# A change to a kernel

A Trainium2 kernel in Tile for eight cores. Each change is traced through the code before it is run; then its result is given, and at the end why.

## The reference

~~~python
import numpy as np
import jax
import jax.numpy as jnp
def _softmax(x, axis=-1):
    return jax.nn.softmax(x, axis=axis)
def _gelu(x):
    return jax.nn.gelu(x, approximate=True)
def _silu(x):
    return jax.nn.silu(x)
def _sigmoid(x):
    return jax.nn.sigmoid(x)
def _layernorm(x, axis=-1, eps=1e-05):
    m = jnp.mean(x, axis=axis, keepdims=True)
    v = jnp.var(x, axis=axis, keepdims=True)
    return (x - m) / jnp.sqrt(v + eps)
def _scatter_add(tgt, idx, src, axis=0):
    return tgt.at[idx].add(src)
def _segment_sum(src, seg, n):
    return jax.ops.segment_sum(src, seg, n)
kernel_name = 'mk_xattn_ffn_d1_seqx_r8_0d5e2b'
def setup_float32(seed: int=0):
    np.random.seed(seed)
    _w = jnp.asarray
    def _rec_inputs():
        import jax
        import jax.numpy as jnp
        _rk = jax.random.key(0)
        x = -7.109e-05 + 0.9999 * jax.random.normal(jax.random.fold_in(_rk, 1), (4, 256, 256), jnp.float32)
        _lenS = 256 - jax.random.randint(jax.random.fold_in(_rk, 7), (4,), 0, max(1, 256 // 4) + 1, jnp.int32)
        _lenS2 = 256 - jax.random.randint(jax.random.fold_in(_rk, 8), (4,), 0, max(1, 256 // 4) + 1, jnp.int32)
        _ctx_512P = jax.random.normal(jax.random.fold_in(_rk, 11), (4, 16, 64), jnp.float32)
        _ctx_512c = jax.random.dirichlet(jax.random.fold_in(_rk, 511), 0.3 * jnp.ones((16,), jnp.float32), (4, 256))
        _ctx_512t = jnp.einsum('bsk,bkd->bsd', _ctx_512c, _ctx_512P)
        _ctx_512t = _ctx_512t * jax.lax.rsqrt(jnp.mean(jnp.square(_ctx_512t)) + 1e-12) * 0.953939
        ctx_512 = 2.81802e-05 + 1.00001 * (_ctx_512t + 0.3 * jax.random.normal(jax.random.fold_in(_rk, 611), (4, 256, 64), jnp.float32))
        return (x, ctx_512)
    x, ctx_512 = _rec_inputs()
    def _L0_xattn_setup():
        import jax, jax.numpy as jnp
        import numpy as np
        EPS = 1e-06
        IMAGE_DIMS = 256
        key = jax.random.key(0)
        k1, k2, k3 = jax.random.split(key, 3)
        B, I, J, D = (16, 256, 256, 64)
        p = jax.random.normal(k1, (B, I, J), dtype=jnp.float32)
        k_v = jax.random.normal(k2, (B, J, D), dtype=jnp.float32)
        W_k = jax.random.normal(k3, (D, D), dtype=jnp.float32) * (1.0 / np.sqrt(D))
        b_k = jnp.zeros((D,), dtype=jnp.float32)
        ln_gamma = jnp.ones((J,), dtype=jnp.float32)
        ln_beta = jnp.zeros((J,), dtype=jnp.float32)
        return {'p': p, 'k_v': k_v, 'W_k': W_k, 'b_k': b_k, 'ln_gamma': ln_gamma, 'ln_beta': ln_beta}
    _L0_xattn_all = _L0_xattn_setup()
    _L0_xattn_in = {k: v for k, v in _L0_xattn_all.items() if k in ('W_k', 'b_k', 'ln_gamma', 'ln_beta')}
    del _L0_xattn_all
    def _L0_ffn_setup():
        import jax, jax.numpy as jnp
        import numpy as np
        B, S, H = (1, 64, 256)
        I = 192
        E = 32
        K = 4
        SCALE = 1.8
        key = jax.random.key(0)
        ks = jax.random.split(key, 9)
        init = lambda k, shape: jax.random.normal(k, shape, jnp.float32) * (1.0 / np.sqrt(shape[-1]))
        return {'x': jax.random.normal(ks[0], (B, S, H), jnp.float32), 'router_w': init(ks[1], (E, H)), 'router_b': jnp.zeros((E,), jnp.float32), 'gate_w': init(ks[2], (E, I, H)), 'up_w': init(ks[3], (E, I, H)), 'down_w': init(ks[4], (E, H, I)), 'shared_gate_w': init(ks[5], (I, H)), 'shared_up_w': init(ks[6], (I, H)), 'shared_down_w': init(ks[7], (H, I))}
    _L0_ffn_all = _L0_ffn_setup()
    _L0_ffn_in = {k: v for k, v in _L0_ffn_all.items() if k in ('router_w', 'router_b', 'gate_w', 'up_w', 'down_w', 'shared_gate_w', 'shared_up_w', 'shared_down_w')}
    del _L0_ffn_all
    return {'x': x, 'ctx_512': ctx_512, 'L0_xattn_W_k': _L0_xattn_in['W_k'], 'L0_xattn_b_k': _L0_xattn_in['b_k'], 'L0_xattn_ln_gamma': _L0_xattn_in['ln_gamma'], 'L0_xattn_ln_beta': _L0_xattn_in['ln_beta'], 'L0_ffn_router_w': _L0_ffn_in['router_w'], 'L0_ffn_router_b': _L0_ffn_in['router_b'], 'L0_ffn_gate_w': _L0_ffn_in['gate_w'], 'L0_ffn_up_w': _L0_ffn_in['up_w'], 'L0_ffn_down_w': _L0_ffn_in['down_w'], 'L0_ffn_shared_gate_w': _L0_ffn_in['shared_gate_w'], 'L0_ffn_shared_up_w': _L0_ffn_in['shared_up_w'], 'L0_ffn_shared_down_w': _L0_ffn_in['shared_down_w']}
def reference_float32(x, ctx_512, L0_xattn_W_k, L0_xattn_b_k, L0_xattn_ln_gamma, L0_xattn_ln_beta, L0_ffn_router_w, L0_ffn_router_b, L0_ffn_gate_w, L0_ffn_up_w, L0_ffn_down_w, L0_ffn_shared_gate_w, L0_ffn_shared_up_w, L0_ffn_shared_down_w):
    import jax
    import jax.numpy as jnp
    def _L0_xattn_ref(p, k_v, W_k, b_k, ln_gamma, ln_beta):
        import jax, jax.numpy as jnp
        import numpy as np
        EPS = 1e-06
        IMAGE_DIMS = 256
        kv = k_v @ W_k.T + b_k
        out = jnp.einsum('bij,bjd->bid', p, kv)
        scale = IMAGE_DIMS ** (-0.5)
        sim = jnp.einsum('bid,bjd->bij', out, kv) * scale
        mu = jnp.mean(sim, axis=-1, keepdims=True)
        var = jnp.var(sim, axis=-1, keepdims=True)
        sim = (sim - mu) * jax.lax.rsqrt(var + EPS) * ln_gamma + ln_beta
        attn = jax.nn.softmax(sim, axis=-1)
        return attn
    def _L0_ffn_ref(x, router_w, router_b, gate_w, up_w, down_w, shared_gate_w, shared_up_w, shared_down_w):
        import jax, jax.numpy as jnp
        import numpy as np
        B, S, H = (1, 64, 256)
        I = 192
        E = 32
        K = 4
        SCALE = 1.8
        b, s, h = x.shape
        xf = x.reshape(-1, h).astype(jnp.float32)
        logits = xf @ router_w.T + router_b
        top_vals, top_idx = jax.lax.top_k(logits, K)
        rw = jax.nn.softmax(top_vals, axis=-1) * SCALE
        combine = jnp.einsum('tke,tk->te', jax.nn.one_hot(top_idx, E, dtype=xf.dtype), rw)
        g = jax.nn.silu(jnp.einsum('th,eih->tei', xf, gate_w))
        u = jnp.einsum('th,eih->tei', xf, up_w)
        routed = jnp.einsum('tei,ehi,te->th', g * u, down_w, combine)
        sg = jax.nn.silu(xf @ shared_gate_w.T)
        su = xf @ shared_up_w.T
        shared = sg * su @ shared_down_w.T
        return (routed + shared).reshape(b, s, h)
    x = x + _L0_xattn_ref(_layernorm(x, axis=-1), ctx_512, L0_xattn_W_k, L0_xattn_b_k, L0_xattn_ln_gamma, L0_xattn_ln_beta)
    x = x + _L0_ffn_ref(_layernorm(x, axis=-1), L0_ffn_router_w, L0_ffn_router_b, L0_ffn_gate_w, L0_ffn_up_w, L0_ffn_down_w, L0_ffn_shared_gate_w, L0_ffn_shared_up_w, L0_ffn_shared_down_w)
    return x
_drawn_inputs = setup_float32
def setup_float32(seed=0):
    import zlib
    import numpy as np
    out = dict(_drawn_inputs(seed))
    spreads = {'L0_xattn_b_k': (0.0, 0.8),
     'L0_xattn_ln_gamma': (1.0, 0.6),
     'L0_xattn_ln_beta': (0.0, 0.8),
     'L0_ffn_router_b': (0.0, 0.1)}
    factors = {'L0_xattn_W_k': 4.379}
    for name, (base, spread) in spreads.items():
        noise = np.random.default_rng([zlib.crc32(name.encode()), seed]).standard_normal(out[name].shape)
        drawn = base * np.exp(spread * noise) if base else spread * noise
        out[name] = jnp.asarray(drawn.astype(out[name].dtype))
    for name, factor in factors.items():
        out[name] = (out[name] * factor).astype(out[name].dtype)
    return out
def setup_inputs():
    return {k: jnp.asarray(v).astype(jnp.bfloat16) for k, v in setup_float32(0).items()}
def reference(**inputs):
    out = reference_float32(**{k: v.astype(jnp.float32) for k, v in inputs.items()})
    return jax.tree.map(lambda v: v.astype(jnp.bfloat16), out)
~~~

## The kernel

This version passes the check below.

~~~python
from concourse import mybir
import concourse.bass as bass
from concourse import replica_groups as rg
F32 = mybir.dt.float32
BF16 = mybir.dt.bfloat16
U32 = mybir.dt.uint32
ACT = mybir.ActivationFunctionType
ALU = mybir.AluOpType
AX = mybir.AxisListType
CAP = 40
N = 8 * CAP
def input_shard_spec():
    return {
        "x": (("core_a", "core_b"), "hbm", None),
        "ctx_512": (("core_a", "core_b"), None, None),
    }
def kernel(tc, ins, outs):
    nc = tc.nc
    with (
        tc.sbuf_pool(name="sb", bufs=1) as sb,
        tc.psum_pool(name="ps", bufs=1) as pp,
        tc.psum_pool(name="pa", bufs=1) as pa,
        tc.manual_schedule(),
    ):
        body(tc, nc, ins, outs, sb, pp, pa)
def body(tc, nc, ins, outs, sb, pp, pa):
    V, S, G, T = nc.vector, nc.scalar, nc.gpsimd, nc.tensor
    def bank(k, dtype=F32):
        return pp.tile([128, 512 if dtype == F32 else 1024], dtype, name=f"b{k}", tag=f"b{k}")
    def tile(name, shape, dtype=BF16):
        return sb.tile(shape, dtype, name=name)
    send = [tile(f"send{j}", [128, 8, 2, CAP]) for j in range(4)]
    recv = [tile(f"recv{j}", [128, 8, 2, CAP]) for j in range(4)]
    send0 = [tile(f"send0{c}", [128, 8, CAP]) for c in range(2)]
    recv0 = [tile(f"recv0{c}", [128, 8, CAP]) for c in range(2)]
    rs = [tile(f"rs{j}", [128, 2, 256]) for j in range(4)]
    qs = [tile(f"qs{j}", [128, 2, 256]) for j in range(4)]
    rt = [tile(f"rt{j}", [128, 256]) for j in range(2)]
    qt = [tile(f"qt{j}", [128, 256]) for j in range(2)]
    fin = tile("fin", [128, 256])
    every = tile("every", [128, 8, 256])
    x = tile("x", [128, 256])
    ctx = tile("ctx", [128, 2, 128])
    wk = tile("wk", [128, 128])
    rw = tile("rw", [32, 256])
    gam = tile("gam", [128, 256])
    bet = tile("bet", [128, 256])
    rb = tile("rb", [128, 32])
    n0 = tile("n0", [128, 4, 256])
    n1 = tile("n1", [128, 4, 256])
    n2 = tile("n2", [128, 4, 256])
    nd = tile("nd", [128, 2, 4, 192])
    ndt = tile("ndt", [128, 2, 4, 64])
    s0 = tile("s0", [128, 256])
    s1 = tile("s1", [128, 256])
    s2 = tile("s2", [128, 256])
    sd = tile("sd", [128, 2, 192])
    idle = tile("idle", [128, 384])
    act_t = [tile(f"at{j}", [128, 2 * N]) for j in range(2)]
    act_m = [tile(f"am{j}", [128, 384]) for j in range(2)]
    sat = tile("sat", [128, 128])
    rhl = tile("rhl", [128, 256])
    cen = tile("cen", [128, 2, 256])
    ident = tile("ident", [128, 128])
    upper = tile("upper", [128, 128])
    slot = tile("slot", [128, CAP, 8])
    ctxc = tile("ctxc", [128, 2, 128])
    ones = tile("ones", [128, 32])
    ncap = tile("ncap", [32, 1], F32)
    over = tile("over", [32, 32], F32)
    flag = tile("flag", [32, 1], F32)
    V.memset(idle[:].bitcast(U32), 0)
    V.memset(wk[:].bitcast(U32), 0)
    pid = nc.sync.partition_id()
    S.dma_start(out=ctx[:, :, 0:64], in_=ins["ctx_512"][0].rearrange("(c p) d -> p c d", p=128))
    S.dma_start(out=x[:], in_=ins["x"][0])
    S.dma_start(out=wk[0:64, 0:64], in_=ins["L0_xattn_W_k"][:, :])
    S.preload_act_table_set("natural_log_exp_and_others")
    es = bass.ds(pid * 4, 4)
    gw, uw, dw = ins["L0_ffn_gate_w"], ins["L0_ffn_up_w"], ins["L0_ffn_down_w"]
    nc.sync.dma_start(out=n0[:], in_=gw[es, 0:128, :].rearrange("e i h -> i e h"))
    nc.sync.dma_start(out=gam[:], in_=ins["L0_xattn_ln_gamma"][:].unsqueeze(0).to_broadcast([128, 256]))
    nc.sync.dma_start(out=rw[:], in_=ins["L0_ffn_router_w"][:, :])
    nc.sync.dma_start(out=n1[:], in_=uw[es, 0:128, :].rearrange("e i h -> i e h"))
    nc.sync.dma_start(out=n2[0:64], in_=gw[es, 128:192, :].rearrange("e i h -> i e h"))
    nc.sync.dma_start(out=n2[64:128], in_=uw[es, 128:192, :].rearrange("e i h -> i e h"))
    nc.sync.dma_start(out=bet[:], in_=ins["L0_xattn_ln_beta"][:].unsqueeze(0).to_broadcast([128, 256]))
    nc.sync.dma_start(out=rb[:], in_=ins["L0_ffn_router_b"][:].unsqueeze(0).to_broadcast([128, 32]))
    sgw, suw, sdw = ins["L0_ffn_shared_gate_w"], ins["L0_ffn_shared_up_w"], ins["L0_ffn_shared_down_w"]
    for c in range(2):
        nc.sync.dma_start(out=nd[:, c], in_=dw[es, c * 128 : (c + 1) * 128, :].rearrange("e p i -> p e i"))
    nc.sync.dma_start(out=s0[:], in_=sgw[0:128, :])
    nc.sync.dma_start(out=s1[:], in_=suw[0:128, :])
    nc.sync.dma_start(out=s2[0:64], in_=sgw[128:192, :])
    nc.sync.dma_start(out=s2[64:128], in_=suw[128:192, :])
    nc.sync.dma_start(out=sd[:], in_=sdw[:, :].rearrange("(c p) i -> p c i", p=128))
    V.memset(cen[:], -1.0 / 256)
    V.memset(ctx[:, :, 64:128], 0.0)
    V.memset(ident[:].bitcast(U32), 0)
    V.memset(upper[:], 1.0)
    V.memset(ctxc[:].bitcast(U32), 0)
    G.affine_select(
        out=cen[:], in_=cen[:], compare_op=ALU.not_equal, fill=255.0 / 256, base=0,
        pattern=[[128, 2], [-1, 256]], channel_multiplier=1,
    )
    G.affine_select(
        out=ident[:], in_=ident[:], compare_op=ALU.not_equal, fill=1.0, base=0,
        pattern=[[-1, 128]], channel_multiplier=1,
    )
    V.memset(rhl[64:128].bitcast(U32), 0)
    for j in range(2):
        V.memset(act_t[j][:].bitcast(U32), 0)
    V.memset(sat[:].bitcast(U32), 0)
    V.memset(ones[:], 1.0)
    V.memset(ncap[:], -float(CAP))
    V.memset(act_m[0][:, N:384], 0.0)
    V.memset(act_m[1][:, 0:64], 0.0)
    G.memset(every[:, 1:8, :].bitcast(U32), 0)
    coll = tc.collective(
        replica_groups=[list(range(8))],
        shared_outs=[t[:] for t in recv0 + recv[1:] + qs + qt] + [every[:]],
        sems=14,
    )
    with coll as cc:
        sems = list(cc.sems)
        G.affine_select(
            out=upper[:], in_=upper[:], compare_op=ALU.is_gt, fill=0.0, base=0,
            pattern=[[1, 128]], channel_multiplier=-1,
        )
        G.iota(
            slot[:], pattern=[[1, CAP], [0, 8]], base=1, channel_multiplier=0, allow_small_or_imprecise_dtypes=True
        )
        wps = [pa.tile([128, 512], F32, name="acc", tag="acc")]
        def warm(n, cols=128):
            for _ in range(n):
                T.matmul(wps[0][:, 0:cols], lhsT=idle[:, 0:128], rhs=idle[:, 0:cols], start=True, stop=True,
                         skip_group_check=True)
        warm(5, 384)
        ps_t = bank(0)
        for c in range(2):
            T.matmul(ps_t[:, 0:256], lhsT=ctx[:, c, :], rhs=cen[:, c, :], start=c == 0, stop=c == 1)
        ps_c = bank(1)
        for o in range(2):
            for c in range(2):
                T.matmul(
                    ps_c[:, o * 64 : o * 64 + 64], lhsT=cen[:, c, o * 128 : (o + 1) * 128],
                    rhs=ctx[:, c, 0:64], start=c == 0, stop=c == 1,
                )
        ps_x = bank(2, BF16)
        for c in range(2):
            T.transpose(ps_x[:, c * 128 : (c + 1) * 128], x[:, c * 128 : (c + 1) * 128], ident[:])
        ps_g = bank(3)
        T.matmul(ps_g[:, 0:128], lhsT=wk[:], rhs=wk[:], start=True, stop=True)
        warm(2)
        st = tile("st", [128, 6], F32)
        mv = tile("mv", [128, 2], F32)
        eps = tile("eps", [128, 1], F32)
        v0 = tile("v0", [128, 1], F32)
        m2 = tile("m2", [128, 1], F32)
        xc = tile("xc", [128, 256], F32)
        rst = tile("rst", [32, 6], F32)
        rmv = tile("rmv", [32, 2], F32)
        rwc = tile("rwc", [32, 256], F32)
        ctxT = tile("ctxT", [128, 256])
        gm = tile("gm", [128, 128])
        xT = tile("xT", [128, 2, 128])
        V.bn_stats(out=st[:], in_=x[:])
        S.copy(out=ctxT[:], in_=ps_t[:, 0:256])
        V.tensor_copy(out=ctxc[:, :, 0:64], in_=ps_c[:, 0:128].rearrange("p (o d) -> p o d", o=2))
        V.tensor_copy(out=xT[:], in_=ps_x[:, 0:256].rearrange("p (c t) -> p c t", c=2))
        S.copy(out=gm[:], in_=ps_g[:, 0:128])
        ps_a = bank(4)
        for c in range(2):
            T.matmul(ps_a[:, 0:128], lhsT=ctxc[:, c, :], rhs=xT[:, c, :], start=c == 0, stop=c == 1)
        ps_h = [bank(5), bank(6)]
        for k in range(2):
            T.matmul(ps_h[k][:, 0:256], lhsT=gm[:], rhs=ctxT[:], start=True, stop=True)
        hT = [tile(f"hT{k}", [128, 256]) for k in range(2)]
        xa = tile("xa", [128, 128])
        V.tensor_copy(out=xa[:], in_=ps_a[:, 0:128])
        V.bn_aggr(out=mv[:], in_=st[:])
        S.copy(out=hT[0][:], in_=ps_h[0][:, 0:256])
        V.scalar_tensor_tensor(
            out=hT[1][:], in0=ps_h[1][:, 0:256], scalar=16.0, in1=gam[:], op0=ALU.mult, op1=ALU.mult
        )
        warm(2)
        ps_s = [bank(0), bank(1)]
        for k in range(2):
            T.matmul(ps_s[k][:, 0:256], lhsT=xa[:], rhs=hT[k][:], start=True, stop=True)
        V.bn_stats(out=rst[:], in_=rw[:])
        V.bn_aggr(out=rmv[:], in_=rst[:])
        V.tensor_scalar(out=rwc[:], in0=rw[:], scalar1=rmv[:, 0:1], scalar2=16.0, op0=ALU.subtract, op1=ALU.mult)
        V.tensor_copy(out=rhl[0:32], in_=rwc[:])
        G.tensor_scalar(out=eps[:], in0=mv[:, 1:2], scalar1=1e-5, scalar2=256.0 * 256.0 * 1e-6, op0=ALU.add, op1=ALU.mult)
        G.tensor_scalar(
            out=v0[:], in0=mv[:, 1:2], scalar1=256.0, scalar2=256.0 * 1e-5 + 1.0 / 256, op0=ALU.mult, op1=ALU.add
        )
        G.tensor_scalar(out=m2[:], in0=mv[:, 0:1], scalar1=1.0 / 256, scalar2=None, op0=ALU.add)
        sq = tile("sq", [128, 256])
        ss = tile("ss", [128, 2], F32)
        lv = tile("lv", [128, 2], F32)
        rstd = tile("rstd", [128, 2], F32)
        S.activation(out=sq[:], in_=ps_s[0][:, 0:256], func=ACT.Square, accum_out=ss[:, 0:1])
        S.activation(out=lv[:, 0:1], in_=ss[:, 0:1], func=ACT.Ln, bias=eps[:], scale=1.0)
        S.activation(out=rstd[:, 0:1], in_=lv[:, 0:1], func=ACT.Exp, scale=-0.5)
        G.tensor_scalar(out=xc[:], in0=x[:], scalar1=m2[:], scalar2=None, op0=ALU.subtract)
        G.tensor_tensor(out=rhl[32:64], in0=rwc[:], in1=rhl[0:32], op=ALU.subtract)
        guT = [[tile(f"guT{j}{c}", [128, 384]) for c in range(2)] for j in range(4)]
        sguT = [tile(f"sguT{c}", [128, 384]) for c in range(2)]
        def gate_up_t(ps, srcs):
            for m, src in enumerate(srcs):
                for c in range(2):
                    o = (c * 3 + m) * 128
                    T.transpose(ps[:, o : o + 128], src[:, c * 128 : (c + 1) * 128], ident[:])
        def gate_up_copy(copy, dst, ps, cs=(0, 1)):
            for c in cs:
                copy(out=dst[c][:], in_=ps[:, c * 384 : (c + 1) * 384])
        pgu = {}
        def expert_w(j, ps):
            pgu[j] = ps
            gate_up_t(pgu[j], [n[:, j, :] for n in (n0, n1, n2)])
        expert_w(0, bank(2, BF16))
        gate_up_copy(S.copy, guT[0], pgu[0])
        expert_w(1, bank(4, BF16))
        expert_w(2, bank(5, BF16))
        warm(2)
        ps_r = bank(3, BF16)
        for c in range(2):
            T.transpose(ps_r[:, c * 128 : (c + 1) * 128], rhl[:, c * 128 : (c + 1) * 128], ident[:])
        warm(2)
        lg = tile("lg", [128, 256], F32)
        V.scalar_tensor_tensor(
            out=lg[:], in0=ps_s[1][:, 0:256], scalar=rstd[:, 0:1], in1=bet[:], op0=ALU.mult, op1=ALU.add
        )
        nmax = tile("nmax", [128, 1], F32)
        V.tensor_reduce(out=nmax[:], in_=lg[:], axis=AX.X, op=ALU.max, negate=True)
        ex = tile("ex", [128, 256])
        es_ = tile("esum", [128, 1], F32)
        S.activation(out=ex[:], in_=lg[:], func=ACT.Exp, bias=nmax[:], scale=1.0, accum_out=es_[:])
        rT = tile("rT", [128, 2, 64])
        V.tensor_copy(
            out=rT[:], in_=ps_r[:, 0:256].rearrange("p (c k) -> p c k", c=2)[:, :, 0:64]
        )
        gate_up_copy(V.tensor_copy, guT[1], pgu[1], (0,))
        ps_l = bank(6)
        for c in range(2):
            for k in range(2):
                T.matmul(
                    ps_l[:, 0:32], lhsT=xT[:, c, :], rhs=rT[:, c, k * 32 : (k + 1) * 32],
                    start=c + k == 0, stop=c + k == 2,
                )
        lx = tile("lx", [128, 32], F32)
        rsum = tile("rsum", [128, 1], F32)
        ps_e = bank(0, BF16)
        for c in range(2):
            T.transpose(ps_e[:, c * 128 : (c + 1) * 128], ex[:, c * 128 : (c + 1) * 128], ident[:])
        dT = [tile("dT0", [128, 4, 256]), tile("dT1", [128, 2, 256])]
        sdT = tile("sdT", [128, 2, 256])
        def down_t(ps, k, j):
            for c in range(2):
                T.transpose(ps[:, k * 256 + c * 128 : k * 256 + c * 128 + 128], nd[:, c, j, 0:128], ident[:])
        warm(6)
        S.activation(out=sq[:], in_=ex[:], func=ACT.Square, accum_out=ss[:, 1:2])
        eT = tile("eT", [128, 2, 128])
        S.copy(out=eT[:], in_=ps_e[:, 0:256].rearrange("p (c t) -> p c t", c=2))
        sx = tile("sx", [128, 1], F32)
        t1 = tile("t1", [128, 1], F32)
        y = tile("y", [128, 256], F32)
        V.reciprocal(out=rsum[:], in_=es_[:])
        V.scalar_tensor_tensor(
            out=lg[:], in0=ex[:], scalar=2.0, in1=xc[:], op0=ALU.mult, op1=ALU.mult, accum_out=sx[:]
        )
        G.tensor_scalar(out=y[:], in0=ex[:], scalar1=rsum[:], scalar2=None, op0=ALU.mult)
        G.tensor_tensor(out=y[:], in0=y[:], in1=xc[:], op=ALU.add)
        V.scalar_tensor_tensor(out=t1[:], in0=ss[:, 1:2], scalar=rsum[:], in1=sx[:], op0=ALU.mult, op1=ALU.add)
        V.tensor_copy(out=lx[:], in_=ps_l[:, 0:32])
        gate_up_copy(V.tensor_copy, guT[1], pgu[1], (1,))
        S.activation(out=lv[:, 1:2], in_=t1[:], func=ACT.Ln, bias=v0[:], scale=rsum[:])
        S.activation(out=rstd[:, 1:2], in_=lv[:, 1:2], func=ACT.Exp, scale=-0.5)
        S.preload_act_table(ACT.Silu)
        ps_la = bank(1)
        for c in range(2):
            for k in range(2):
                T.matmul(
                    ps_la[:, 0:32], lhsT=eT[:, c, :], rhs=rT[:, c, k * 32 : (k + 1) * 32],
                    start=c + k == 0, stop=c + k == 2,
                )
        expert_w(3, pa.tile([128, 1024], BF16, name="acc", tag="acc"))
        psd = bank(2, BF16)
        for j in range(2):
            down_t(psd, j, j)
        psd1 = bank(3, BF16)
        for j in range(2):
            down_t(psd1, j, 2 + j)
        sgps = bank(4, BF16)
        gate_up_t(sgps, [s0, s1, s2])
        l1 = tile("l1", [128, 32], F32)
        lo = tile("lo", [128, 36], F32)
        m4 = tile("m4", [128, 8], F32)
        NEG = -1.0e30
        G.memset(lo[:, 32:36], NEG)
        G.memset(m4[:], NEG)
        V.scalar_tensor_tensor(out=l1[:], in0=ps_la[:, 0:32], scalar=rsum[:], in1=lx[:], op0=ALU.mult, op1=ALU.add)
        V.scalar_tensor_tensor(
            out=lo[:, 0:32], in0=l1[:], scalar=rstd[:, 1:2], in1=rb[:], op0=ALU.mult, op1=ALU.add
        )
        xn = tile("xn", [128, 256])
        G.tensor_scalar(out=xn[:], in0=y[:], scalar1=rstd[:, 1:2], scalar2=16.0, op0=ALU.mult, op1=ALU.mult)
        m8 = tile("m8", [128, 8], F32)
        V.max(out=m8[:], in_=lo[:, 0:32])
        left = tile("left", [128, 36], F32)
        top = tile("top", [128, 32], F32)
        nh = tile("nh", [128, 1], F32)
        th = tile("th", [128, 2, 32], F32)
        ws = tile("ws", [128, 1], F32)
        cw = tile("cw", [128, 4, 8])
        G.tensor_scalar(out=nh[:], in0=m8[:, 0:1], scalar1=-0.5, scalar2=None, op0=ALU.mult)
        G.tensor_copy(out=m4[:, 0:4], in_=m8[:, 0:4])
        G.tensor_copy(out=ndt[:], in_=nd[:, :, :, 128:192])
        mask = tile("mask", [128, 32])
        V.tensor_scalar(out=mask[:], in0=lo[:, 0:32], scalar1=m8[:, 3:4], scalar2=None, op0=ALU.is_ge)
        gate_up_copy(V.tensor_copy, guT[2], pgu[2], (1,))
        ps_p = bank(0)
        T.matmul(ps_p[:, 0:32], lhsT=upper[:], rhs=mask[:], start=True, stop=True)
        ps_o = bank(1)
        T.matmul(ps_o[0:32, 0:32], lhsT=ones[:], rhs=mask[:], start=True, stop=True)
        for m in range(2):
            for c in range(2):
                o = 512 + m * 256 + c * 128
                T.transpose(psd1[:, o : o + 128], sd[:, c, m * 64 : m * 64 + 128], ident[:])
        for c in range(2):
            T.transpose(sgps[:, 768 + c * 128 : 896 + c * 128], xn[:, c * 128 : (c + 1) * 128], ident[:])
        q = tile("q", [128, 4, 8])
        V.scalar_tensor_tensor(
            out=q[:].rearrange("p j d -> p d j"), in0=ps_p[:, 0:32].rearrange("p (d j) -> p d j", j=4), scalar=1.0,
            in1=mask[:].rearrange("p (d j) -> p d j", j=4), op0=ALU.add, op1=ALU.mult,
        )
        S.activation(out=over[:], in_=ps_o[0:32, 0:32], func=ACT.Relu, bias=ncap[:], scale=1.0, accum_out=flag[:])
        gate_up_copy(S.copy, guT[2], pgu[2], (0,))
        pm = tile("pm", [128, 4, CAP, 8])
        gps = {}
        def onehot(e, j):
            e.tensor_tensor(
                out=pm[:, j], in0=slot[:], in1=q[:, j, :].unsqueeze(1).to_broadcast([128, CAP, 8]), op=ALU.is_equal
            )
        def gather(j):
            gps[j] = [bank(k) for k in ((6, 1), (0, 5))[j % 2]]
            for c in range(2):
                T.matmul(
                    gps[j][c][:, 0:N], lhsT=xn[:, c * 128 : (c + 1) * 128],
                    rhs=pm[:, j].rearrange("p s d -> p (s d)"), start=True, stop=True,
                )
        def collect(j, second=V.tensor_copy):
            for c, copy in ((0, S.copy), (1, second)):
                to = send[j][:, :, c, :] if j else send0[c][:]
                copy(out=to.rearrange("p d s -> p s d"), in_=gps[j][c][:, 0:N].rearrange("p (s d) -> p s d", d=8))
                if j == 0:
                    inc = cc.remote_dma_broadcast_einops(
                        recv0[c][:], send0[c][:], remote_sem=sems[13 * c], rearrange="R p S f -> S p R f"
                    )
                    cc.wait_inc(sems[13 * c], inc, acquire=[recv0[c][:]])
            if j == 0:
                return
            inc = cc.remote_dma_broadcast_einops(
                recv[j][:].rearrange("p r c s -> p r (c s)"), send[j][:].rearrange("p r c s -> p r (c s)"),
                remote_sem=sems[j], rearrange="R p S f -> S p R f",
            )
            cc.wait_inc(sems[j], inc, acquire=[recv[j][:]])
        onehot(V, 0)
        gather(0)
        onehot(V, 1)
        gather(1)
        for j in range(2):
            for c in range(2):
                T.transpose(
                    psd[:, 512 + j * 256 + c * 128 : 640 + j * 256 + c * 128],
                    ndt[:, c, 2 * j : 2 * j + 2, :].rearrange("p j i -> p (j i)"), ident[:],
                )
        onehot(V, 2)
        V.match_replace(out=left[:], in_to_replace=m4[:], in_values=lo[:], imm_value=NEG)
        collect(0)
        gather(2)
        onehot(V, 3)
        collect(1)
        gather(3)
        collect(2)
        collect(3)
        V.tensor_tensor(out=top[:], in0=left[:, 0:32], in1=lo[:, 0:32], op=ALU.not_equal)
        S.copy(out=dT[0][:, 0:2, :], in_=psd[:, 0:512].rearrange("p (j h) -> p j h", j=2))
        V.tensor_copy(out=dT[0][:, 2:4, :], in_=psd[:, 512:1024].rearrange("p (j h) -> p j h", j=2))
        pw = tile("pw", [128, 4, 32, 8])
        pwt = tile("pwt", [128, 4, 8, 8])
        def weigh(j):
            b = 8 * (j % 2)
            G.tensor_tensor(
                out=pw[:, j], in0=pm[:, j, b : b + 32], in1=cw[:, j, :].unsqueeze(1).to_broadcast([128, 32, 8]),
                op=ALU.mult,
            )
            b = 32 - 32 * (j % 2)
            G.tensor_tensor(
                out=pwt[:, j], in0=pm[:, j, b : b + 8], in1=cw[:, j, :].unsqueeze(1).to_broadcast([128, 8, 8]),
                op=ALU.mult,
            )
        up = {}
        def expert_up(j):
            up[j] = {}
            for m, k in zip((2, 0, 1), ((6, 1, 0), (5, 2, 1), (0, 5, 2), (6, 5, 0))[j]):
                up[j][m] = bank(k)
            order = [(m, c) for m in (2, 0, 1) for c in range(2)]
            if j == 0:
                order[1:3] = [(0, 0), (2, 1)]
            for m, c in order:
                T.matmul(
                    up[j][m][:, 0:N], lhsT=guT[j][c][:, m * 128 : (m + 1) * 128],
                    rhs=recv[j][:, :, c, :] if j else recv0[c][:], start=c == 0, stop=c == 1,
                )
        def expert_act(j):
            g = sb.tile([128, N], BF16, name="g", bufs=2)
            gt = sb.tile([128, N], BF16, name="gt", bufs=2)
            S.activation(out=gt[64:128], in_=up[j][2][0:64, 0:N], func=ACT.Silu)
            S.activation(out=g[:], in_=up[j][0][:, 0:N], func=ACT.Silu)
            b = 64 * (j % 2)
            def mult(out, gate, up_):
                V.tensor_tensor(
                    out=out.rearrange("p (s o) -> p s o", o=8), in0=gate.rearrange("p (o s) -> p s o", o=8),
                    in1=up_.rearrange("p (o s) -> p s o", o=8), op=ALU.mult,
                )
            mult(act_t[j // 2][b : b + 64, j % 2 * N : j % 2 * N + N], gt[64:128], up[j][2][64:128, 0:N])
            if j == 1:
                V.reciprocal(out=th[:, 1, :], in_=th[:, 1, :])
                V.scalar_tensor_tensor(
                    out=top[:], in0=th[:, 0, :], scalar=1.0, in1=th[:, 1, :], op0=ALU.mult, op1=ALU.mult,
                    accum_out=ws[:],
                )
            mult(act_m[j % 2][:, b : b + N], g[:], up[j][1][:, 0:N])
            if j == 1:
                V.reciprocal(out=ws[:], in_=ws[:])
        pos, pts = {}, {}
        def expert_down(j):
            if j < 3:
                po = bank((6, 1, 2)[j])
                po = [po[:, 0:256], po[:, 256:512]]
            else:
                po = [bank(k)[:, 0:256] for k in (3, 4)]
            odd = j % 2
            if not odd:
                pts[j // 2] = acc[:, 256:512]
            pt = pts[j // 2]
            main, tail = dT[j // 2][:, odd, :], dT[0][:, 2 + j // 2, :]
            if odd:
                T.matmul(pt, lhsT=act_m[0][:, 256:384], rhs=dT[j // 2][:, 0, :], start=True, stop=False, skip_group_check=True)
                T.matmul(pt, lhsT=act_m[1][:, 0:128], rhs=main, start=False, stop=False, skip_group_check=True)
                T.matmul(pt, lhsT=act_t[j // 2][:, 256:384], rhs=tail, start=False, stop=True, skip_group_check=True)
            for k, o in enumerate(po):
                c = (k + odd) * 128
                T.matmul(o, lhsT=act_m[odd][:, c : c + 128], rhs=main, start=True, stop=False)
                c += 256 * odd
                T.matmul(o, lhsT=act_t[j // 2][:, c : c + 128], rhs=tail, start=False, stop=True)
            pos[j] = po
        def expert_return(j):
            po, pt = pos[j], pts[j // 2]
            if j % 2:
                k = j // 2
                S.copy(out=rt[k][:], in_=pt)
                inc = cc.remote_dma_broadcast_einops(
                    qt[k][:], rt[k][:], remote_sem=sems[8 + k], rearrange="R (a S) f -> S (a R) f"
                )
                cc.wait_inc(sems[8 + k], inc, acquire=[qt[k][:]])
            S.copy(out=rs[j][:, 0, :], in_=po[0])
            V.tensor_copy(out=rs[j][:, 1, :], in_=po[1])
            inc = cc.remote_dma_broadcast_einops(
                qs[j][:], rs[j][:], remote_sem=sems[4 + j], rearrange="R (a S) b f -> S (a R) b f"
            )
            cc.wait_inc(sems[4 + j], inc, acquire=[qs[j][:]])
        expert_up(0)
        pT = [tile(f"pT{j}", [128, 2, 2, 128]) for j in range(2)]
        pTt = tile("pTt", [128, 2, 128])
        def one_hot_t(ps, j):
            for k in range(2):
                for b in range(2):
                    o = (k * 2 + b) * 128
                    T.transpose(
                        ps[:, o : o + 128],
                        pw[:, 2 * j + k].rearrange("p s d -> p (s d)")[:, b * 128 : (b + 1) * 128], ident[:],
                    )
            T.transpose(ps[:, 512:640], pwt[:, 2 * j : 2 * j + 2].rearrange("p j s d -> p (j s d)"), ident[:])
        def one_hot_copy(copy, ps, j):
            copy(out=pT[j][:], in_=ps[:, 0:512].rearrange("p (j b t) -> p j b t", j=2, b=2))
            copy(out=pTt[:, j, :], in_=ps[:, 512:640])
        expert_act(0)
        S.activation(out=th[:, 0, :], in_=lo[:, 0:32], func=ACT.Tanh, bias=nh[:], scale=0.5)
        G.tensor_scalar(out=th[:, 1, :], in0=th[:, 0, :], scalar1=-1.0, scalar2=1.0, op0=ALU.mult, op1=ALU.add)
        G.tensor_scalar(out=th[:, 0, :], in0=th[:, 0, :], scalar1=1.0, scalar2=None, op0=ALU.add)
        G.tensor_tensor(out=th[:, 0, :], in0=th[:, 0, :], in1=top[:], op=ALU.mult)
        expert_up(1)
        expert_act(1)
        gate_up_copy(S.copy, guT[3], pgu[3])
        acc = pa.tile([128, 512], F32, name="acc", tag="acc")
        G.tensor_scalar(
            out=cw[:].rearrange("p j d -> p d j"), in0=top[:].rearrange("p (d j) -> p d j", j=4),
            scalar1=ws[:], scalar2=1.8, op0=ALU.mult, op1=ALU.mult,
        )
        weigh(0)
        weigh(1)
        xnT = tile("xnT", [128, 2, 128])
        S.copy(out=dT[1][:], in_=psd1[:, 0:512].rearrange("p (j h) -> p j h", j=2))
        gate_up_copy(S.copy, sguT, sgps, (0,))
        V.tensor_copy(out=sdT[:], in_=psd1[:, 512:1024].rearrange("p (m h) -> p m h", m=2))
        expert_down(0)
        expert_up(2)
        expert_return(0)
        weigh(2)
        weigh(3)
        expert_act(2)
        expert_down(1)
        expert_up(3)
        expert_return(1)
        expert_act(3)
        gate_up_copy(S.copy, sguT, sgps, (1,))
        S.copy(out=xnT[:], in_=sgps[:, 768:1024].rearrange("p (c t) -> p c t", c=2))
        expert_down(2)
        pso0 = bank(1, BF16)
        one_hot_t(pso0, 0)
        expert_return(2)
        one_hot_copy(V.tensor_copy, pso0, 0)
        expert_down(3)
        sg = tile("sg", [128, 2, 128])
        sa = tile("sa", [128, 128])
        def own_up(ps):
            for m in range(3):
                for c in range(2):
                    T.matmul(
                        ps[:, m * 128 : (m + 1) * 128], lhsT=sguT[c][:, m * 128 : (m + 1) * 128], rhs=xnT[:, c, :],
                        start=c == 0, stop=c == 1,
                    )
        def own_act(ps):
            S.activation(out=sg[:, 0, :], in_=ps[:, 0:128], func=ACT.Silu)
            S.activation(out=sg[64:128, 1, :], in_=ps[0:64, 256:384], func=ACT.Silu)
            V.tensor_tensor(out=sa[:], in0=sg[:, 0, :], in1=ps[:, 128:256], op=ALU.mult)
            V.tensor_tensor(out=sat[64:128], in0=sg[64:128, 1, :], in1=ps[64:128, 256:384], op=ALU.mult)
        pss = bank(5)
        own_up(pss)
        pso1 = bank(6, BF16)
        one_hot_t(pso1, 1)
        expert_return(3)
        V.tensor_copy(out=pT[1][:, 0], in_=pso1[:, 0:256].rearrange("p (b t) -> p b t", b=2))
        own_act(pss)
        S.copy(out=pT[1][:, 1], in_=pso1[:, 256:512].rearrange("p (b t) -> p b t", b=2))
        S.copy(out=pTt[:, 1, :], in_=pso1[:, 512:640])
        def add(lhsT, rhs, start=False, stop=False):
            T.matmul(acc[:, 0:256], lhsT=lhsT, rhs=rhs, start=start, stop=stop, skip_group_check=True)
        def combine(j, last=False):
            for b in range(2):
                add(pT[j // 2][:, j % 2, b, :], qs[j][:, b, :], start=j + b == 0, stop=last and b == 1)
        def beyond():
            E = mybir.EngineType
            I32 = mybir.dt.int32
            ow = tile("ow", [128, 32], F32)
            V.scalar_tensor_tensor(
                out=ow[:].rearrange("p (d j) -> p d j", j=4), in0=q[:].rearrange("p j d -> p d j"), scalar=float(CAP),
                in1=top[:].rearrange("p (d j) -> p d j", j=4), op0=ALU.is_gt, op1=ALU.mult,
            )
            V.tensor_scalar(out=ow[:], in0=ow[:], scalar1=ws[:], scalar2=1.8, op0=ALU.mult, op1=ALU.mult)
            ids = tile("ids", [32, 32], F32)
            lst = tile("lst", [32, 32], F32)
            num = tile("num", [32, 1], F32)
            lsti = tile("lsti", [32, 32], I32)
            numi = tile("numi", [32, 1], I32)
            V.tensor_scalar(out=over[:], in0=over[:], scalar1=0.0, scalar2=None, op0=ALU.is_gt)
            V.tensor_reduce(out=num[:], in_=over[:], axis=AX.X, op=ALU.add)
            G.iota(ids[:], pattern=[[1, 32]], base=1, channel_multiplier=0, allow_small_or_imprecise_dtypes=True)
            V.tensor_tensor(out=ids[:], in0=ids[:], in1=over[:], op=ALU.mult)
            for k in range(4):
                V.max(out=lst[:, k * 8 : k * 8 + 8], in_=ids[:])
                if k < 3:
                    V.match_replace(
                        out=ids[:], in_to_replace=lst[:, k * 8 : k * 8 + 8], in_values=ids[:], imm_value=0.0
                    )
            V.tensor_scalar(out=lst[:], in0=lst[:], scalar1=-1.0, scalar2=0.0, op0=ALU.add, op1=ALU.max)
            V.tensor_copy(out=lsti[:], in_=lst[:])
            V.tensor_copy(out=numi[:], in_=num[:])
            n = nc.values_load(numi[0:1, 0:1], min_val=0, max_val=32)
            with tc.For_i(0, n) as i:
                e = nc.values_load(lsti[0:1, bass.ds(i, 1)], engines=[E.SP, E.DVE], min_val=0, max_val=31)
                one = bass.ds(e, 1)
                def row(w, a, b):
                    return w[one, a:b, :].rearrange("e i h -> i (e h)")
                nc.sync.dma_start(out=s0[:], in_=row(gw, 0, 128))
                nc.sync.dma_start(out=s1[:], in_=row(uw, 0, 128))
                nc.sync.dma_start(out=s2[0:64], in_=row(gw, 128, 192))
                nc.sync.dma_start(out=s2[64:128], in_=row(uw, 128, 192))
                for c in range(2):
                    nc.sync.dma_start(out=sd[:, c], in_=row(dw, c * 128, c * 128 + 128))
                pg = bank(0, BF16)
                gate_up_t(pg, [s0, s1, s2])
                gate_up_copy(S.copy, sguT, pg)
                pd = bank(1, BF16)
                for m in range(2):
                    for c in range(2):
                        o = m * 256 + c * 128
                        T.transpose(pd[:, o : o + 128], sd[:, c, m * 64 : m * 64 + 128], ident[:])
                S.copy(out=sdT[:], in_=pd[:, 0:512].rearrange("p (m h) -> p m h", m=2))
                pu = bank(2)
                own_up(pu)
                own_act(pu)
                po = bank(3)
                T.matmul(po[:, 0:256], lhsT=sa[:], rhs=sdT[:, 0, :], start=True, stop=False)
                T.matmul(po[:, 0:256], lhsT=sat[:], rhs=sdT[:, 1, :], start=False, stop=True)
                V.scalar_tensor_tensor(
                    out=y[:], in0=po[:, 0:256], scalar=ow[:, one], in1=y[:], op0=ALU.mult, op1=ALU.add
                )
        combine(0)
        combine(1)
        add(pTt[:, 0, :], qt[0][:])
        combine(2)
        add(sa[:], sdT[:, 0, :])
        add(sat[:], sdT[:, 1, :])
        add(pTt[:, 1, :], qt[1][:])
        combine(3, True)
        E = mybir.EngineType
        flagged = nc.values_load(
            flag[0:1, 0:1].bitcast(mybir.dt.int32), engines=[E.PE, E.Activation, E.DVE, E.SP, E.Pool],
            skip_runtime_bounds_check_because="only compared with 0",
        )
        with tc.If(flagged != 0):
            beyond()
        V.scalar_tensor_tensor(out=fin[:], in0=acc[:, 0:256], scalar=m2[:], in1=y[:], op0=ALU.add, op1=ALU.add)
        out = outs[0].rearrange("b s h -> (b s) h").rearrange("(r p) f -> p r f", p=128)
        nc.sync.dma_start(out=out[:, 0, :], in_=fin[:])
        pieces = [slice(0, 32), slice(32, 80), slice(80, 128)]
        for arm in tc.SwitchCoreId([mybir.EngineType.Pool], n=128):
            rank = arm.logical % 8
            phys = [rg.logical_to_physical_core_id(arm.logical - rank + r, arm.node_id_4) for r in range(8)]
            masks = [rg.get_dma_mask_from_physical(phys[r], phys[0]) for r in range(8)]
            to = rg.PhysicalAddress.from_phys(phys[0])
            for k, rows in enumerate(pieces):
                if rank:
                    cc.remote_dma(
                        every[rows, rank, :], fin[rows, :], remote_sem=sems[10 + k], pid=to.pnc, routing_id=to.rid,
                        dma_engine_mask=masks[rank],
                    )
                else:
                    cc.wait_inc(sems[10 + k], sum(m.bit_count() for m in masks[1:]), acquire=[every[rows, 1:8, :]])
        for k, rows in enumerate(pieces):
            (nc.scalar if k % 2 else nc.sync).dma_start(out=out[rows, 1:8, :], in_=every[rows, 1:8, :])
~~~

## The check

Each version is built for the chip and then run in the instruction-level simulator with its race detector on. The run must end, and the outputs must be finite and agree with the reference within bounds. A version can fail by a data race, a semaphore race, a deadlock, NaN or inf, wrong values, a read of memory that it has not written, or a refusal by the build. The simulator fills memory that was never written with NaN and refuses most reads of bytes that still belong to an earlier tile. Tile gives a tile its slot at its first write; tiles of one tag take their slots in the order in which the code first writes them, while other ready work may be reordered; a deadlock over slots is found when the kernel is built.

## Change 1, to the kernel above

~~~diff
--- before.py
+++ after.py
@@ -57,7 +57,7 @@
     sd = tile("sd", [128, 2, 192])
     idle = tile("idle", [128, 384])
     act_t = [tile(f"at{j}", [128, 2 * N]) for j in range(2)]
-    act_m = [tile(f"am{j}", [128, 384]) for j in range(2)]
+    act_m = [tile(f"am{j}", [128, 384]) for j in range(4)]
     sat = tile("sat", [128, 128])
     rhl = tile("rhl", [128, 256])
     cen = tile("cen", [128, 2, 256])
@@ -113,8 +113,8 @@
     V.memset(sat[:].bitcast(U32), 0)
     V.memset(ones[:], 1.0)
     V.memset(ncap[:], -float(CAP))
-    V.memset(act_m[0][:, N:384], 0.0)
-    V.memset(act_m[1][:, 0:64], 0.0)
+    for j in range(4):
+        V.memset(act_m[j][:, N:384] if j % 2 == 0 else act_m[j][:, 0:64], 0.0)
     G.memset(every[:, 1:8, :].bitcast(U32), 0)
     coll = tc.collective(
         replica_groups=[list(range(8))],
@@ -432,7 +432,7 @@
                     out=top[:], in0=th[:, 0, :], scalar=1.0, in1=th[:, 1, :], op0=ALU.mult, op1=ALU.mult,
                     accum_out=ws[:],
                 )
-            mult(act_m[j % 2][:, b : b + N], g[:], up[j][1][:, 0:N])
+            mult(act_m[j][:, b : b + N], g[:], up[j][1][:, 0:N])
             if j == 1:
                 V.reciprocal(out=ws[:], in_=ws[:])
         pos, pts = {}, {}
@@ -448,12 +448,12 @@
             pt = pts[j // 2]
             main, tail = dT[j // 2][:, odd, :], dT[0][:, 2 + j // 2, :]
             if odd:
-                T.matmul(pt, lhsT=act_m[0][:, 256:384], rhs=dT[j // 2][:, 0, :], start=True, stop=False, skip_group_check=True)
-                T.matmul(pt, lhsT=act_m[1][:, 0:128], rhs=main, start=False, stop=False, skip_group_check=True)
+                T.matmul(pt, lhsT=act_m[j - 1][:, 256:384], rhs=dT[j // 2][:, 0, :], start=True, stop=False, skip_group_check=True)
+                T.matmul(pt, lhsT=act_m[j][:, 0:128], rhs=main, start=False, stop=False, skip_group_check=True)
                 T.matmul(pt, lhsT=act_t[j // 2][:, 256:384], rhs=tail, start=False, stop=True, skip_group_check=True)
             for k, o in enumerate(po):
                 c = (k + odd) * 128
-                T.matmul(o, lhsT=act_m[odd][:, c : c + 128], rhs=main, start=True, stop=False)
+                T.matmul(o, lhsT=act_m[j][:, c : c + 128], rhs=main, start=True, stop=False)
                 c += 256 * odd
                 T.matmul(o, lhsT=act_t[j // 2][:, c : c + 128], rhs=tail, start=False, stop=True)
             pos[j] = po
@@ -503,18 +503,18 @@
         weigh(0)
         weigh(1)
         xnT = tile("xnT", [128, 2, 128])
-        S.copy(out=dT[1][:], in_=psd1[:, 0:512].rearrange("p (j h) -> p j h", j=2))
-        gate_up_copy(S.copy, sguT, sgps, (0,))
-        V.tensor_copy(out=sdT[:], in_=psd1[:, 512:1024].rearrange("p (m h) -> p m h", m=2))
         expert_down(0)
         expert_up(2)
         expert_return(0)
         weigh(2)
         weigh(3)
         expert_act(2)
+        S.copy(out=dT[1][:], in_=psd1[:, 0:512].rearrange("p (j h) -> p j h", j=2))
+        gate_up_copy(S.copy, sguT, sgps, (0,))
         expert_down(1)
         expert_up(3)
         expert_return(1)
+        V.tensor_copy(out=sdT[:], in_=psd1[:, 512:1024].rearrange("p (m h) -> p m h", m=2))
         expert_act(3)
         gate_up_copy(S.copy, sguT, sgps, (1,))
         S.copy(out=xnT[:], in_=sgps[:, 768:1024].rearrange("p (c t) -> p c t", c=2))
~~~

### Trace

1. The diff, hunk by hunk.
 - Hunk 1: `act_m` grows from two tiles to four, `am0`..`am3`, each [128, 384] bf16 (768 bytes per partition).
 - Hunk 2: the two zero memsets become a loop of four on VectorE: columns N:384 (320:384) for even j, 0:64 for odd j.
 - Hunk 3: `expert_act` writes `act_m[j]` in place of `act_m[j % 2]`.
 - Hunk 4: `expert_down` reads `act_m[j - 1]` and `act_m[j]` where it read index 0, 1 and `odd`.
 - Hunk 5: three evacuations move. The `dT[1]` copy (S, from `psd1`, tag b3) and the `sguT[0]` copy (S, from `sgps`, tag b4) go from before `expert_down(0)` to between `expert_act(2)` and `expert_down(1)`. The `sdT` copy (V, from `psd1`) goes to after `expert_return(1)`.
 No semaphore index, pool or shape outside `act_m` changes.

2. Space and names. Two more 768-byte tiles add 1536 bytes. The large tiles are a few KiB each (`send`, `recv` 5120 bytes together for each list, `n0`..`n2` 6144, `guT` 6144, `every` 4096), and the total is of the order of tens of KiB against about 208 KiB usable. The growth is small. The names `am2` and `am3` occur nowhere else, so no slot is shared with another tile.

3. Are all 384 columns of each `act_m[j]` written before a matmul reads them?
 - j = 0: b = 64*(0%2) = 0, so `mult(act_m[j][:, b : b + N], ...)` writes 0:320; the memset writes 320:384.
 - j = 1: b = 64 writes 64:384; the memset writes 0:64.
 - j = 2: b = 0 writes 0:320; the loop's third trip has `j % 2 == 0` and zeroes 320:384.
 - j = 3: b = 64 writes 64:384; the fourth trip zeroes 0:64.
 The two parts meet exactly and never overlap, on all 128 partitions. The memsets stand before the collective, long before `expert_act`. The destination is bf16 SBUF, so the 4-byte PSUM write rule does not bear on it. No unwritten column remains.

4. Do the reads take the right expert? In `expert_down(1)`, odd = 1: `act_m[0][:, 256:384]` holds expert 0 slots 256..319 and 64 zeros; `act_m[1][:, 0:128]` holds 64 zeros and expert 1 slots 0..63. So `pt` rows 0:64 belong to expert 0 and 64:128 to expert 1. `main` is `dT[0][:, 1, :]` and the first right operand is `dT[0][:, 0, :]`.
 In `expert_down(3)`: `act_m[2][:, 256:384]` with `dT[1][:, 0, :]`, and `act_m[3][:, 0:128]` with `dT[1][:, 1, :]`. The same shape, right experts.
 The `po` loop: j = 0 and 2 use c = 0, 128; j = 1 and 3 use c = 128, 256, ending at 384. The later `c += 256 * odd` addresses `act_t`, giving 384, 512 for odd j, ending at 640 = 2N. The tail halves `act_t[j // 2]` are untouched. The values are those of the earlier indexing.

5. Was there an ordering that the shared `am0`/`am1` gave and something else used? Before, the main mult of expert 2 waited for the reads of `act_m[0]` by `expert_down(0)` and by the `pt` matmul in `expert_down(1)`. In the trace order `expert_act(2)` precedes `expert_down(1)`. Thus in the earlier text the `pt` matmul of experts 0 and 1 read `act_m[0]` after expert 2 had overwritten it?

6. Testing that: the order is `expert_down(0)`, `expert_up(2)`, `expert_return(0)`, `weigh`, `expert_act(2)`, `expert_down(1)`. With two buffers, `act_m[0][:, 256:384]` in `expert_down(1)` would hold expert 2's activations, paired with `dT[0][:, 0, :]`, which is expert 0's down matrix. That would make the tail of expert 0 wrong for slots 256..319, unless few of those slots carry tokens: column index is d-major or slot-major after `mult`.
 The mult's output view is "p (s o)", o = 8, so columns 256..319 are slots 32..39 of each destination. Those are filled only if a core sends more than 32 of its 128 tokens to the expert. The effect on the earlier version's check is thus limited, and the changed version reads `act_m[j - 1]`, which for j = 1 is `am0`, written only by expert 0. The change removes this overwrite rather than adding one.

7. The moved `dT[1]` copy: who reads `dT[1]` first? `dT[j // 2]` with j = 0, 1 is `dT[0]`, and the tails use `dT[0][:, 2 + j // 2, :]`. So `expert_down(2)` is the first reader of `dT[1]`, after the copy at its new place. Closed by `main, tail = dT[j // 2][:, odd, :], dT[0][:, 2 + j // 2, :]`.

8. The moved `sguT[0]` and `sdT` copies: `own_up(pss)` is the first matmul reading `sguT`, and stands after `expert_down(3)`. `sdT` is first read by `add(sa[:], sdT[:, 0, :])`, later still. Both come after their copies in the text.

9. Bank life. Do tags b3 or b4 get a new tile before the old one's last read? After `psd1` and `sgps` the tag list is: up(0) 6,1,0; up(1) 5,2,1; down(0) 6; up(2) 0,5,2; down(1) 1; up(3) 6,5,0; down(2) 2; `pso0` 1. Banks 3 and 4 come up again at `(3, 4)` in `expert_down(3)`. By then `dT[1]`, `sdT`, both `sguT` copies and `xnT` have been issued in the text. No reader follows the new tile.

10. Could a queue cycle form under the manual order? TensorE reaches `expert_down(2)` after down(0), up(2), down(1), up(3). ScalarE reaches the `dT[1]` copy after the Silus of expert 2, which need only up(2). The V `sdT` copy follows V's copy in `expert_return(1)`, which needs down(1). TensorE's `expert_down(3)` needs that `sdT` copy for bank 3; V reaches it without anything from down(2) or later. Every wait points back in the text, so no cycle.

11. Bank conflict: S reads `psd1` columns 0:512 and V reads 512:1024 of the same bank. The Trainium skill states that ScalarE and VectorE reading one bank and quadrant together raise a collision. The framework serializes same-bank accesses of two engines within one tensor, and the V copy now stands further from the S copy. TensorE's use of the other banks in that window does not touch b3 or b4.

12. Remote traffic: the `rs`/`rt` sends, the `cc.wait_inc` lines and sems 4..9 keep their order. `rt` is still copied from `pt` before the next pair starts in `expert_down(3)`, whose `start=True` on `acc` follows `expert_return(1)` in the text.

13. Weighing: no new unwritten read, collision, cycle or wrong index was found. The riskiest new access is `expert_down(2)` reading `dT[1]` after its late copy, closed by the copy's place before `expert_down(1)`. The forecast is a pass.

Verdict before the run: it passes the check (chance of passing: 95 in 100).

### Result

The version passed the check.

## Why change 1 passed

A near version gave wrong values:

~~~text
AssertionError: relative error 1.837981e-01 > 2e-2
assert 0.1837980997381376 < 0.02
~~~

From that version to this one (the hunks that bear on the fault; 3 others are left out):

~~~diff
--- before.py
+++ after.py
@@ -58,5 +58,5 @@
     idle = tile("idle", [128, 384])
     act_t = [tile(f"at{j}", [128, 2 * N]) for j in range(2)]
-    act_m = [tile(f"am{j}", [128, 384]) for j in range(2)]
+    act_m = [tile(f"am{j}", [128, 384]) for j in range(4)]
     sat = tile("sat", [128, 128])
     rhl = tile("rhl", [128, 256])
@@ -129,8 +129,5 @@
         )
         G.iota(
-            slot[:, 0:32], pattern=[[1, 32], [0, 8]], base=9, channel_multiplier=0, allow_small_or_imprecise_dtypes=True
-        )
-        G.iota(
-            slot[:, 32:40], pattern=[[1, 8], [0, 8]], base=1, channel_multiplier=0, allow_small_or_imprecise_dtypes=True
+            slot[:], pattern=[[1, CAP], [0, 8]], base=1, channel_multiplier=0, allow_small_or_imprecise_dtypes=True
         )
         wps = [pa.tile([128, 512], F32, name="acc", tag="acc")]
@@ -436,5 +433,5 @@
                     accum_out=ws[:],
                 )
-            mult(act_m[j % 2][:, b : b + N], g[:], up[j][1][:, 0:N])
+            mult(act_m[j][:, b : b + N], g[:], up[j][1][:, 0:N])
             if j == 1:
                 V.reciprocal(out=ws[:], in_=ws[:])
@@ -452,10 +449,10 @@
             main, tail = dT[j // 2][:, odd, :], dT[0][:, 2 + j // 2, :]
             if odd:
-                T.matmul(pt, lhsT=act_m[0][:, 256:384], rhs=dT[j // 2][:, 0, :], start=True, stop=False, skip_group_check=True)
-                T.matmul(pt, lhsT=act_m[1][:, 0:128], rhs=main, start=False, stop=False, skip_group_check=True)
+                T.matmul(pt, lhsT=act_m[j - 1][:, 256:384], rhs=dT[j // 2][:, 0, :], start=True, stop=False, skip_group_check=True)
+                T.matmul(pt, lhsT=act_m[j][:, 0:128], rhs=main, start=False, stop=False, skip_group_check=True)
                 T.matmul(pt, lhsT=act_t[j // 2][:, 256:384], rhs=tail, start=False, stop=True, skip_group_check=True)
             for k, o in enumerate(po):
                 c = (k + odd) * 128
-                T.matmul(o, lhsT=act_m[odd][:, c : c + 128], rhs=main, start=True, stop=False)
+                T.matmul(o, lhsT=act_m[j][:, c : c + 128], rhs=main, start=True, stop=False)
                 c += 256 * odd
                 T.matmul(o, lhsT=act_t[j // 2][:, c : c + 128], rhs=tail, start=False, stop=True)
~~~

The easiest place to break is the tail product of experts 0 and 1. In `expert_down(1)`, `pt` takes `act_m[j - 1][:, 256:384]`, but `expert_act(2)` stands before it in the code. With two buffers, expert 2's `mult(act_m[j % 2][:, b : b + N], ...)` has already overwritten expert 0's activations. Program order fixes the data dependency, so the late matmul reads expert 2's finite values against `dT[0][:, 0, :]`: no race, wrong numbers. That order is in the code.

With four buffers, `mult(act_m[j][:, b : b + N], ...)` puts expert 2 in `am2`, so `am0` still holds expert 0.

The near version kept two buffers and numbered the slots differently: positions 0:32 had ranks 9 to 40, and positions 32:40 had ranks 1 to 8. Columns 256:320 are slots 32 to 39, so the first eight tokens each core sends to local expert 0 went through the stale read. That fits `relative error 1.837981e-01 > 2e-2`, though the message names no buffer.

The kernel before the change has the same overwrite. Its plain `base=1` numbering protected it: slots 32 to 39 fill only when a core sends more than 32 of its 128 tokens to that expert; otherwise `pwt` is zero there. Whether the check's input fills any of them is not shown.

On a chip. No chip run of this version is shown, and a pass in the simulator leaves that open.

The trace in hindsight. Steps 4 to 6 decided it: they found the stale read and that the change removes it.

Step 4: its "slots 256..319" and "slots 0..63" are column positions; there are 40 slots per sender, and these positions are slots 32 to 39 and 0 to 7. "The values are those of the earlier indexing" holds for the `po` loop, not for the `pt` read of `act_m[0]`, as step 6 finds.

Step 5: the mult of expert 2 "waited for the reads" by "the `pt` matmul in `expert_down(1)`" is false; that matmul comes later in the code, as step 6 implies.

Step 6: `am0`, "written only by expert 0": the memset also writes columns 320:384. Its slots 32..39 "of each destination" are those of each sending core, because the eight blocks of `recv0` are indexed by sender.

Step 9: the tag list "After `psd1` and `sgps`" leaves out `ps_p` (0), `ps_o` (1) and the gathers (6, 1 and 0, 5); none is bank 3 or 4.

Step 10: Silus that "need only up(2)": `g` and `gt` have `bufs=2`, so expert 2's also wait for expert 0's mults.

The pass settles the doubt over a cycle; a bank conflict is not among the faults that the check names.

To carry over. When one accumulation combines buffers of a pair but runs after the next stage's activation, check whether that stage reuses a buffer of the pair. If it does, check which slots the stale columns feed before any renumbering of slots.
